# Reordering of the phase-1 schedule around the second tile's retrieval sum: stores and weight loads on the sync queue, bias spreading, evacuations and the fuse step

A Trainium2 kernel in raw Bass, reviewed for correctness before it was run.

## The reference

~~~python
import numpy as np
import jax
import jax.numpy as jnp
def _softmax(x, axis=-1):
    return jax.nn.softmax(x, axis=axis)
def _gelu(x):
    return jax.nn.gelu(x, approximate=True)
def _silu(x):
    return jax.nn.silu(x)
def _sigmoid(x):
    return jax.nn.sigmoid(x)
def _layernorm(x, axis=-1, eps=1e-05):
    m = jnp.mean(x, axis=axis, keepdims=True)
    v = jnp.var(x, axis=axis, keepdims=True)
    return (x - m) / jnp.sqrt(v + eps)
def _scatter_add(tgt, idx, src, axis=0):
    return tgt.at[idx].add(src)
def _segment_sum(src, seg, n):
    return jax.ops.segment_sum(src, seg, n)
kernel_name = 'mk_rec_standalone_d1_rec_r8_f955ca'
def setup_inputs(seed: int=0):
    np.random.seed(seed)
    _w = jnp.asarray
    def _rec_inputs():
        import jax
        import jax.numpy as jnp
        _rk = jax.random.key(seed)
        r_user_rep = -0.000928989 + 1.00043 * jax.random.normal(jax.random.fold_in(_rk, 1), (512, 512), jnp.float32)
        r_indices = jnp.stack([jax.random.randint(jax.random.fold_in(jax.random.fold_in(_rk, 2), 0), (512,), 55, 99965, jnp.int32), jax.random.randint(jax.random.fold_in(jax.random.fold_in(_rk, 2), 1), (512,), 48, 12496, jnp.int32), jax.random.randint(jax.random.fold_in(jax.random.fold_in(_rk, 2), 2), (512,), 45, 99915, jnp.int32), jax.random.randint(jax.random.fold_in(jax.random.fold_in(_rk, 2), 3), (512,), 60, 99946, jnp.int32), jax.random.randint(jax.random.fold_in(jax.random.fold_in(_rk, 2), 4), (512,), 7, 99948, jnp.int32), jax.random.randint(jax.random.fold_in(jax.random.fold_in(_rk, 2), 5), (512,), 33, 99999, jnp.int32), jax.random.randint(jax.random.fold_in(jax.random.fold_in(_rk, 2), 6), (512,), 75, 99987, jnp.int32), jax.random.randint(jax.random.fold_in(jax.random.fold_in(_rk, 2), 7), (512,), 20, 99950, jnp.int32), jax.random.randint(jax.random.fold_in(jax.random.fold_in(_rk, 2), 8), (512,), 14, 99970, jnp.int32), jax.random.randint(jax.random.fold_in(jax.random.fold_in(_rk, 2), 9), (512,), 36, 99989, jnp.int32), jax.random.randint(jax.random.fold_in(jax.random.fold_in(_rk, 2), 10), (512,), 4, 99993, jnp.int32), jax.random.randint(jax.random.fold_in(jax.random.fold_in(_rk, 2), 11), (512,), 56, 99973, jnp.int32), jax.random.randint(jax.random.fold_in(jax.random.fold_in(_rk, 2), 12), (512,), 15, 99974, jnp.int32), jax.random.randint(jax.random.fold_in(jax.random.fold_in(_rk, 2), 13), (512,), 97, 99986, jnp.int32), jax.random.randint(jax.random.fold_in(jax.random.fold_in(_rk, 2), 14), (512,), 23, 99998, jnp.int32), jax.random.randint(jax.random.fold_in(jax.random.fold_in(_rk, 2), 15), (512,), 57, 99994, jnp.int32), jax.random.randint(jax.random.fold_in(jax.random.fold_in(_rk, 2), 16), (512,), 6, 12495, jnp.int32), jax.random.randint(jax.random.fold_in(jax.random.fold_in(_rk, 2), 17), (512,), 1, 12469, jnp.int32), jax.random.randint(jax.random.fold_in(jax.random.fold_in(_rk, 2), 18), (512,), 24, 99879, jnp.int32), jax.random.randint(jax.random.fold_in(jax.random.fold_in(_rk, 2), 19), (512,), 200, 99973, jnp.int32), jax.random.randint(jax.random.fold_in(jax.random.fold_in(_rk, 2), 20), (512,), 89, 12495, jnp.int32), jax.random.randint(jax.random.fold_in(jax.random.fold_in(_rk, 2), 21), (512,), 68, 99881, jnp.int32), jax.random.randint(jax.random.fold_in(jax.random.fold_in(_rk, 2), 22), (512,), 2, 99901, jnp.int32), jax.random.randint(jax.random.fold_in(jax.random.fold_in(_rk, 2), 23), (512,), 74, 12479, jnp.int32), jax.random.randint(jax.random.fold_in(jax.random.fold_in(_rk, 2), 24), (512,), 53, 99950, jnp.int32), jax.random.randint(jax.random.fold_in(jax.random.fold_in(_rk, 2), 25), (512,), 69, 99982, jnp.int32), jax.random.randint(jax.random.fold_in(jax.random.fold_in(_rk, 2), 26), (512,), 175, 99910, jnp.int32), jax.random.randint(jax.random.fold_in(jax.random.fold_in(_rk, 2), 27), (512,), 135, 99953, jnp.int32), jax.random.randint(jax.random.fold_in(jax.random.fold_in(_rk, 2), 28), (512,), 19, 99994, jnp.int32), jax.random.randint(jax.random.fold_in(jax.random.fold_in(_rk, 2), 29), (512,), 122, 99955, jnp.int32), jax.random.randint(jax.random.fold_in(jax.random.fold_in(_rk, 2), 30), (512,), 8, 99927, jnp.int32), jax.random.randint(jax.random.fold_in(jax.random.fold_in(_rk, 2), 31), (512,), 13, 99979, jnp.int32), jax.random.randint(jax.random.fold_in(jax.random.fold_in(_rk, 2), 32), (512,), 120, 99930, jnp.int32), jax.random.randint(jax.random.fold_in(jax.random.fold_in(_rk, 2), 33), (512,), 5, 99972, jnp.int32), jax.random.randint(jax.random.fold_in(jax.random.fold_in(_rk, 2), 34), (512,), 81, 99879, jnp.int32), jax.random.randint(jax.random.fold_in(jax.random.fold_in(_rk, 2), 35), (512,), 2, 99958, jnp.int32), jax.random.randint(jax.random.fold_in(jax.random.fold_in(_rk, 2), 36), (512,), 2, 99998, jnp.int32), jax.random.randint(jax.random.fold_in(jax.random.fold_in(_rk, 2), 37), (512,), 57, 99983, jnp.int32), jax.random.randint(jax.random.fold_in(jax.random.fold_in(_rk, 2), 38), (512,), 63, 99987, jnp.int32), jax.random.randint(jax.random.fold_in(jax.random.fold_in(_rk, 2), 39), (512,), 35, 99956, jnp.int32), jax.random.randint(jax.random.fold_in(jax.random.fold_in(_rk, 2), 40), (512,), 1, 12490, jnp.int32), jax.random.randint(jax.random.fold_in(jax.random.fold_in(_rk, 2), 41), (512,), 27, 99969, jnp.int32), jax.random.randint(jax.random.fold_in(jax.random.fold_in(_rk, 2), 42), (512,), 0, 12495, jnp.int32), jax.random.randint(jax.random.fold_in(jax.random.fold_in(_rk, 2), 43), (512,), 25, 99926, jnp.int32), jax.random.randint(jax.random.fold_in(jax.random.fold_in(_rk, 2), 44), (512,), 28, 99839, jnp.int32), jax.random.randint(jax.random.fold_in(jax.random.fold_in(_rk, 2), 45), (512,), 5, 99986, jnp.int32), jax.random.randint(jax.random.fold_in(jax.random.fold_in(_rk, 2), 46), (512,), 20, 99986, jnp.int32), jax.random.randint(jax.random.fold_in(jax.random.fold_in(_rk, 2), 47), (512,), 4, 99981, jnp.int32), jax.random.randint(jax.random.fold_in(jax.random.fold_in(_rk, 2), 48), (512,), 55, 99954, jnp.int32), jax.random.randint(jax.random.fold_in(jax.random.fold_in(_rk, 2), 49), (512,), 21, 99978, jnp.int32)], axis=1)
        return (r_user_rep, r_indices)
    r_user_rep, r_indices = _rec_inputs()
    def _L0_rec_setup():
        import jax, jax.numpy as jnp
        import numpy as np
        key = jax.random.key(seed)
        ks = jax.random.split(key, 6)
        B, K, V, H = (256, 50, 12500, 512)
        return {'user_rep': jax.random.normal(ks[0], (B, H), dtype=jnp.float32), 'indices': jax.random.randint(ks[1], (B, K), 0, V, dtype=jnp.int64), 'item_embeddings': jax.random.normal(ks[2], (V, H), dtype=jnp.float32), 'W_fuse': jax.random.normal(ks[3], (2 * H, H), dtype=jnp.float32) * (1.0 / np.sqrt(2 * H)), 'b_fuse': jnp.zeros((H,), dtype=jnp.float32), 'W_proj': jax.random.normal(ks[4], (H, V), dtype=jnp.float32) * (1.0 / np.sqrt(H)), 'b_proj': jnp.zeros((V,), dtype=jnp.float32)}
    _L0_rec_all = _L0_rec_setup()
    _L0_rec_in = {k: v for k, v in _L0_rec_all.items() if k in ('item_embeddings', 'W_fuse', 'b_fuse', 'W_proj', 'b_proj')}
    del _L0_rec_all
    return {'r_user_rep': r_user_rep, 'r_indices': r_indices, 'L0_rec_item_embeddings': _L0_rec_in['item_embeddings'], 'L0_rec_W_fuse': _L0_rec_in['W_fuse'], 'L0_rec_b_fuse': _L0_rec_in['b_fuse'], 'L0_rec_W_proj': _L0_rec_in['W_proj'], 'L0_rec_b_proj': _L0_rec_in['b_proj']}
def reference(r_user_rep, r_indices, L0_rec_item_embeddings, L0_rec_W_fuse, L0_rec_b_fuse, L0_rec_W_proj, L0_rec_b_proj):
    import jax
    import jax.numpy as jnp
    def _L0_rec_ref(user_rep, indices, item_embeddings, W_fuse, b_fuse, W_proj, b_proj):
        import jax, jax.numpy as jnp
        import numpy as np
        retrieved = jnp.mean(item_embeddings[indices], axis=1)
        fused_input = jnp.concatenate([user_rep, retrieved], axis=1)
        fused_rep = fused_input @ W_fuse + b_fuse
        logits = fused_rep @ W_proj + b_proj
        return logits
    y = _L0_rec_ref(r_user_rep, r_indices, L0_rec_item_embeddings, L0_rec_W_fuse, L0_rec_b_fuse, L0_rec_W_proj, L0_rec_b_proj)
    return y
_drawn_inputs = setup_inputs
def setup_inputs(seed=0):
    import zlib
    import numpy as np
    out = dict(_drawn_inputs(seed))
    spreads = {'L0_rec_b_fuse': (0.0, 0.1), 'L0_rec_b_proj': (0.0, 0.1)}
    factors = {}
    for name, (base, spread) in spreads.items():
        noise = np.random.default_rng([zlib.crc32(name.encode()), seed]).standard_normal(out[name].shape)
        drawn = base * np.exp(spread * noise) if base else spread * noise
        out[name] = jnp.asarray(drawn.astype(out[name].dtype))
    for name, factor in factors.items():
        out[name] = (out[name] * factor).astype(out[name].dtype)
    return out
~~~

## The kernel before

This version passed the check below.

~~~python
from contextlib import ExitStack
import concourse.bass as bass
from concourse import mybir
P = 128
F32 = mybir.dt.float32
F32R = mybir.dt.float32r
I32 = mybir.dt.int32
ALU = mybir.AluOpType
ACT = mybir.ActivationFunctionType
AX_X = mybir.AxisListType.X
ACC_SLOTS = 5
LAPS = 2
TURN = LAPS * ACC_SLOTS
MIN_TURNS = 2
CHUNK = 500
RESIDENT = 8
EARLY = 3
LATE = 6
AHEAD = 2
ROUND_F32 = float(2 ** 23)
def retrieval_scores(nc, user, indices, table, w_fuse, b_fuse, w_proj, b_proj, out):
    B, H = user.shape
    K = indices.shape[1]
    V = table.shape[0]
    TILES = B // P
    HK = H // P
    CHUNKS = V // CHUNK
    LAST = V - 1
    PAD = (K + 7) // 8 * 8
    PAIRS = RESIDENT // 2
    PHASE1 = TILES * RESIDENT
    assert B % P == 0 and H % P == 0 and V % CHUNK == 0 and K % TURN == 0 and TILES == 4 and HK == 4
    assert LATE == RESIDENT - 2 and RESIDENT % 2 == 0 and (CHUNKS - 1) % RESIDENT == 0 and CHUNKS > 2 * RESIDENT
    idx_dram = indices.rearrange("(t p) k -> p t k", p=P)
    user_dram = user.rearrange("(t p) h -> p t h", p=P)
    wf_dram = w_fuse.rearrange("(s k p) n -> s p k n", s=2, p=P)
    bf_dram = b_fuse.rearrange("(k p) -> p k", p=P)
    wp_dram = w_proj.rearrange("(k p) v -> k p v", p=P)
    bp_dram = b_proj.rearrange("(a v) -> a v", a=1)
    out_dram = out.rearrange("(t p) v -> t p v", p=P)
    with ExitStack() as ctx:
        def sb(name, shape, dt=F32):
            return ctx.enter_context(nc.sbuf_tensor(name, shape, dt))
        def sem(name):
            return ctx.enter_context(nc.semaphore(name))
        w_hi = sb("w_hi", [P, RESIDENT, HK, CHUNK], F32R)
        w_lo = sb("w_lo", [P, RESIDENT, HK, CHUNK], F32R)
        w_raw = sb("w_raw", [P, 2, HK, CHUNK])
        f_hi = sb("f_hi", [P, TILES, HK, P], F32R)
        f_lo = sb("f_lo", [P, TILES, HK, P], F32R)
        acc = sb("acc", [P, 2, ACC_SLOTS, H])
        early = sb("early", [P, 2, HK, 512])
        user_t = early[:, 0, :, 0:B]
        wf_user = early[:, 1, :, 0:H]
        bias = early[:, :, :, :].rearrange("p a k n -> p (a k) n")
        bias_rows = bias[0:RESIDENT, RESIDENT - 1, 0:CHUNK]
        user_sb = acc[:, 1, 0:TILES, :]
        wf_ret = sb("wf_ret", [P, HK, H])
        ret_t = sb("ret_t", [P, HK, P])
        last_row = sb("last_row", [P, H])
        bf_col = sb("bf_col", [P, HK])
        out_sb = sb("out_sb", [P, TILES, CHUNK])
        key = out_sb[:, 0, 0:TILES * K].rearrange("p (t k) -> p t k", k=K)
        flags = out_sb[:, 1, 0:TILES * K].rearrange("p (t k) -> p t k", k=K)
        key_left = out_sb[:, 2, 0:2 * K].rearrange("p (a k) -> p a k", k=K)
        ones_row = out_sb[0:1, 3, 0:P]
        ident = sb("ident", [P, P])
        idx = sb("idx", [P, TILES, K], I32)
        key_sorted = sb("key_sorted", [P, PAD])
        rows = sb("rows", [P, TILES, PAD], I32)
        lap_rows = sb("lap_rows", [P, LAPS, ACC_SLOTS], I32)
        n_inner = sb("n_inner", [P, TILES])
        turns_f = sb("turns_f", [1, TILES])
        turns_i = sb("turns_i", [1, TILES], I32)
        n_left = sb("n_left", [P, TILES])
        banks = [ctx.enter_context(nc.psum_tensor(f"bank{i}", [P, 512], F32)) for i in range(8)]
        fused_ps = banks[0:HK]
        tr_ps = banks[4]
        pair_ps = banks[5:7]
        small_ps = banks[7]
        phase2_ps = fused_ps
        idx_landed = sem("idx_landed")
        user_landed = sem("user_landed")
        wf_user_landed = sem("wf_user_landed")
        wf_ret_landed = sem("wf_ret_landed")
        last_landed = sem("last_landed")
        last_spread = sem("last_spread")
        last_ready = sem("last_ready")
        bf_landed = sem("bf_landed")
        w_landed = [[sem(f"w_landed{e}_{k}") for k in range(HK)] for e in range(2)]
        bias_rows_landed = sem("bias_rows_landed")
        bias_spread = sem("bias_spread")
        bias_ready = sem("bias_ready")
        bias_landed = sem("bias_landed")
        out_stored = [sem(f"out_stored{t}") for t in range(TILES)]
        gathered = [[sem(f"gathered{t}_{s}") for s in range(ACC_SLOTS)] for t in range(TILES)]
        lap_rows_set = [sem(f"lap_rows_set{t}") for t in range(TILES)]
        sum_landed = sem("sum_landed")
        gathers_issued = sem("gathers_issued")
        pool_const = sem("pool_const")
        ident_ready = sem("ident_ready")
        ones_ready = sem("ones_ready")
        dve_step = sem("dve_step")
        rows_ready = sem("rows_ready")
        counted = sem("counted")
        counts_moved = sem("counts_moved")
        turns_ready = sem("turns_ready")
        turns_spread = sem("turns_spread")
        user_turned = sem("user_turned")
        user_t_ready = sem("user_t_ready")
        user_fused = sem("user_fused")
        summed = sem("summed")
        ret_turned = sem("ret_turned")
        ret_ready = sem("ret_ready")
        fused = sem("fused")
        f_hi_ready = sem("f_hi_ready")
        f_ready = sem("f_ready")
        hi_ready = sem("hi_ready")
        lo_ready = sem("lo_ready")
        projected = sem("projected")
        evacuated = sem("evacuated")
        def out_slot(t, c):
            return c % TILES if t == 0 else 2 * (t % 2) + c % 2
        def stored_before(t, e):
            return sum(out_slot(u, c) == (e if t == TILES else out_slot(t, e)) for u in range(t) for c in range(RESIDENT))
        def phase2_all(engine, ahead, body):
            step = ahead // 2
            for base in range(PAIRS, CHUNKS // 2, PAIRS):
                for a, b, d in ((0, PAIRS - step, step), (PAIRS - step, PAIRS, step - PAIRS)):
                    inside = min(b, (CHUNKS - 1) // 2 - step - base)
                    if inside > a:
                        with engine.Fori(a, inside) as j:
                            for e in range(2):
                                body(base + j, e, j, j + d)
                    for j in range(max(a, inside), b):
                        for e in range(2):
                            body(base + j, e, j, j + d if 2 * (base + j) + e + ahead < CHUNKS else None)
            body(CHUNKS // 2, 0, 0, None)
        def bias_ps(c):
            return pair_ps[c] if c < 2 else small_ps
        block = ctx.enter_context(nc.Block())
        @block.sync
        def _(sp):
            def load_unit(pair, e, k, wait=True):
                if wait:
                    sp.wait_ge(lo_ready, pair * (2 * HK) + (e - 2) * HK + k + 1)
                sp.dma_start(w_raw[:, e, k, :], wp_dram[k, :, bass.ds((2 * pair + e) * CHUNK, CHUNK)])\
                  .then_inc(w_landed[e][k], 16)
            def load_bias(c, slot):
                sp.dma_start(bias[:, bass.ds(slot, 1), 0:CHUNK],
                             bp_dram[:, bass.ds(c * CHUNK, CHUNK)].unsqueeze(1).to_broadcast([P, 1, CHUNK]))\
                  .then_inc(bias_landed, 16)
            def store(t, c, group, slot):
                sp.wait_ge(evacuated, group + 1)
                sp.dma_start(out_dram[t, :, bass.ds(c * CHUNK, CHUNK)], out_sb[:, slot, :])\
                  .then_inc(out_stored[slot], 16)
            def after_gather(lap, s):
                sp.wait_ge(gathered[0][s], 16 * (lap + 1))
            def load_wf_ret(k):
                sp.dma_start(wf_ret[:, k, :], wf_dram[1, :, k, :]).then_inc(wf_ret_landed, 16)
            sp.dma_start(idx[:], idx_dram).then_inc(idx_landed, 16)
            sp.dma_start(last_row[0:1, :], table[LAST:V, :]).then_inc(last_landed, 16)
            for k in range(HK):
                after_gather(0, k + 1)
                load_unit(0, 0, k, wait=False)
            for k in range(HK):
                after_gather(2 + k // 2, 2 * (k % 2))
                load_wf_ret(k)
            for c in range(1, EARLY + 2):
                if c == 2:
                    sp.wait_ge(user_fused, HK)
                    sp.dma_start(bias_rows, b_proj[0:RESIDENT * CHUNK].rearrange("(c n) -> c n", n=CHUNK))\
                      .then_inc(bias_rows_landed, 16)
                for k in range(HK):
                    load_unit(c // 2, c % 2, k, wait=c >= 2)
            def load_chunk(c):
                for k in range(HK):
                    load_unit(c // 2, c % 2, k)
            for c in range(EARLY + 2, LATE):
                load_chunk(c)
            for c in range(LATE - TILES):
                store(0, c, c, out_slot(0, c))
            sp.wait_ge(gathers_issued, 2)
            for c in range(LATE, RESIDENT):
                load_chunk(c)
                store(0, c - TILES, c - TILES, out_slot(0, c))
            for c in range(RESIDENT - TILES, RESIDENT):
                store(0, c, c, out_slot(0, c))
            for t in range(1, TILES - 1):
                with sp.Fori(0, PAIRS) as j:
                    for e in range(2):
                        store(t, 2 * j + e, t * RESIDENT + 2 * j + e, out_slot(t, e))
            for c in range(RESIDENT, RESIDENT + 2):
                load_chunk(c)
            t = TILES - 1
            for j in range(RESIDENT):
                store(t, j, t * RESIDENT + j, out_slot(t, j))
                load_unit(PAIRS + 1, j // HK, j % HK)
                if j < 2 + AHEAD:
                    if j:
                        sp.wait_ge(bias_landed, 16 * j)
                    load_bias(RESIDENT + j, j)
            def phase2(pair, e, ring, ring_ahead):
                c = 2 * pair + e
                for t in range(TILES):
                    store(t, c, TILES * c + t, t)
                    if ring_ahead is not None:
                        load_unit(pair + 1 + AHEAD // 2, e, t)
                        if t == 0:
                            sp.wait_ge(bias_landed, 16 * (c + AHEAD + 2 - RESIDENT))
                            load_bias(c + AHEAD + 2, 2 * ring_ahead + e)
            phase2_all(sp, AHEAD + 2, phase2)
            for t in range(TILES):
                sp.wait_ge(out_stored[t], 16 * (CHUNKS - RESIDENT + stored_before(TILES, t)))
        @block.gpsimd
        def _(pool):
            nc.gpsimd.memset(ident[:], 0.0).then_inc(pool_const, 1)
            nc.gpsimd.memset(ones_row, 1.0).then_inc(ones_ready, 1)
            pool.wait_ge(pool_const, 1)
            nc.gpsimd.affine_select(out=ident[:], in_=ident[:], compare_op=ALU.not_equal, fill=1.0, base=0,
                                    pattern=[[-1, P]], channel_multiplier=1).then_inc(ident_ready, 1)
            def gather(t, s, column, **how):
                return nc.gpsimd.indirect_dma_start(
                    out=acc[:, t % 2, s, :], out_offset=None, in_=table,
                    in_offset=bass.IndirectOffsetOnAxis(ap=column, axis=0), **how)
            for t in range(TILES):
                pool.wait_ge(rows_ready, 1 if t == 0 else PAD // 8 + t)
                if t == 1:
                    pool.wait_ge(user_turned, HK)
                if t >= 2:
                    pool.wait_ge(ret_turned, t - 1)
                for s in range(ACC_SLOTS):
                    gather(t, s, rows[:, t, s:s + 1]).then_inc(gathered[t][s], 16)
                if t == 0:
                    pool.wait_ge(rows_ready, 2)
                for s in range(ACC_SLOTS):
                    pool.wait_ge(gathered[t][s], 16)
                    gather(t, s, rows[:, t, ACC_SLOTS + s:ACC_SLOTS + s + 1], compute_op=ALU.add)\
                        .then_inc(gathered[t][s], 16)
                if t == 0:
                    pool.wait_ge(turns_ready, 1)
                    pool.wait_ge(rows_ready, PAD // 8)
                turns = pool.value_load(turns_i[0:1, t:t + 1], min_val=MIN_TURNS, max_val=K // TURN)
                with pool.Fori(1, turns) as turn:
                    for lap in range(LAPS):
                        first = (turn * LAPS + lap) * ACC_SLOTS
                        nc.gpsimd.tensor_copy(lap_rows[:, lap, :], rows[:, t, bass.ds(first, ACC_SLOTS)])\
                          .then_inc(lap_rows_set[t], 1)
                        pool.wait_ge(lap_rows_set[t], turn * LAPS + (lap + 1 - LAPS))
                        for s in range(ACC_SLOTS):
                            pool.wait_ge(gathered[t][s], turn * (16 * LAPS) + 16 * lap)
                            pool.sem_inc(sum_landed, 1)
                            gather(t, s, lap_rows[:, lap, s:s + 1], compute_op=ALU.add).then_inc(gathered[t][s], 16)
                pool.sem_inc(gathers_issued, 1)
        @block.scalar
        def _(act):
            def split_hi(pair, e, slot, free=None, units=range(HK)):
                for k in units:
                    act.wait_ge(w_landed[e][k], pair * 16 + 16)
                    if free is not None and k == 0:
                        act.wait_ge(projected, free)
                    nc.scalar.copy(w_hi[:, bass.ds(slot, 1), k, :], w_raw[:, e, k:k + 1, :]).then_inc(hi_ready, 1)
            act.dma_start(user_sb, user_dram).then_inc(user_landed, 16)
            act.dma_start(wf_user, wf_dram[0]).then_inc(wf_user_landed, 16)
            with nc.allow_non_contiguous_dma(reason="512 words, once"):
                act.dma_start(bf_col[:], bf_dram).then_inc(bf_landed, 16)
            for k in range(HK):
                act.wait_ge(user_turned, k + 1)
                nc.scalar.copy(user_t[:, k, :], banks[k][:, :]).then_inc(user_t_ready, 1)
            def spread_bias(c):
                act.wait_ge(bias_spread, c + 1)
                nc.scalar.copy(bias[:, c, 0:CHUNK], bias_ps(c)[:, 0:CHUNK]).then_inc(bias_ready, 1)
            def mean(t):
                act.wait_ge(ret_turned, t + 1)
                if t:
                    act.wait_ge(fused, HK * t)
                nc.scalar.mul(ret_t[:], tr_ps[:, :].rearrange("p (k n) -> p k n", k=HK), 1.0 / K)\
                  .then_inc(ret_ready, 1)
            def fused_hi(t, k):
                act.wait_ge(fused, HK * t + k + 1)
                nc.scalar.activation(f_hi[:, t, k, :], fused_ps[k][:, t * P:(t + 1) * P], ACT.Identity,
                                     bias=bf_col[:, k:k + 1]).then_inc(f_hi_ready, 1)
            act.wait_ge(last_spread, 1)
            nc.scalar.copy(last_row[:], pair_ps[0][:, :]).then_inc(last_ready, 1)
            split_hi(0, 0, 0)
            mean(0)
            act.wait_ge(bf_landed, 16)
            for k in range(HK):
                split_hi(0, 1, 1, units=(k,))
                fused_hi(0, k)
            for c in range(2):
                spread_bias(c)
            for c in range(2, LATE + 1):
                if c == LATE:
                    mean(1)
                split_hi(c // 2, c % 2, c)
                spread_bias(c)
            for k in range(HK):
                split_hi(LATE // 2, 1, LATE + 1, units=(k,))
                fused_hi(1, k)
            spread_bias(LATE + 1)
            for t in range(2, TILES):
                mean(t)
                for k in range(HK):
                    fused_hi(t, k)
            with act.Fori(0, PAIRS) as j:
                for e in range(2):
                    split_hi(j + PAIRS, e, 2 * j + e, 2 * j + (TILES - 1) * RESIDENT + e + 1)
            with act.Fori(0, PAIRS) as j:
                for e in range(2):
                    split_hi(j + 2 * PAIRS, e, 2 * j + e, j * (2 * TILES) + PHASE1 + TILES * (e + 1))
            split_hi(CHUNKS // 2, 0, 0, PHASE1 + TILES * RESIDENT + TILES)
        @block.vector
        def _(dve):
            steps = [0]
            def then(instruction):
                steps[0] += 1
                instruction.then_inc(dve_step, 1)
                dve.wait_ge(dve_step, steps[0])
            def split_lo(e, slot, k, count):
                dve.wait_ge(hi_ready, count)
                nc.vector.tensor_tensor(w_lo[:, bass.ds(slot, 1), k, :], w_raw[:, e, k:k + 1, :],
                                        w_hi[:, bass.ds(slot, 1), k, :].bitcast(F32), ALU.subtract)\
                  .then_inc(lo_ready, 1)
            def sort(t):
                src = key[:, t, :]
                for n in range(PAD // 8):
                    top = key_sorted[:, 8 * n:8 * n + 8]
                    then(nc.vector.max(top, src))
                    if t == 0:
                        nc.vector.tensor_scalar(rows[:, t, 8 * n:8 * n + 8], top, -1.0, float(LAST),
                                                ALU.mult, ALU.add).then_inc(rows_ready, 1)
                    if n < PAD // 8 - 1:
                        rest = key_left[:, n % 2, :]
                        then(nc.vector.match_replace(out=rest, in_to_replace=top, in_values=src, imm_value=0.0))
                        src = rest
                if t:
                    nc.vector.tensor_scalar(rows[:, t, :], key_sorted[:], -1.0, float(LAST), ALU.mult, ALU.add)\
                      .then_inc(rows_ready, 1)
                dve.wait_ge(rows_ready, PAD // 8 + t)
            dve.wait_ge(idx_landed, 16)
            then(nc.vector.tensor_scalar(key, idx[:], 0.0, float(V), ALU.is_lt, ALU.mult))
            then(nc.vector.tensor_tensor(key, key, idx[:], ALU.add))
            then(nc.vector.tensor_scalar(key, key, 0.0, float(LAST), ALU.max, ALU.min))
            then(nc.vector.tensor_scalar(key, key, -1.0, float(LAST), ALU.mult, ALU.add))
            sort(0)
            then(nc.vector.tensor_scalar(flags, key, 0.0, None, ALU.is_gt))
            nc.vector.tensor_reduce(n_inner[:], flags, AX_X, ALU.add).then_inc(counted, 1)
            dve.wait_ge(counts_moved, 1)
            then(nc.vector.tensor_reduce(turns_f[:], small_ps[0:1, :].rearrange("a (t p) -> a t p", p=P), AX_X, ALU.max))
            then(nc.vector.tensor_scalar(turns_f[:], turns_f[:], float(TURN * MIN_TURNS), 1.0 / TURN,
                                         ALU.max, ALU.mult))
            then(nc.vector.tensor_scalar(turns_f[:], turns_f[:], 0.5 - 0.5 / TURN, ROUND_F32, ALU.add, ALU.add))
            then(nc.vector.tensor_scalar(turns_f[:], turns_f[:], ROUND_F32, None, ALU.subtract))
            nc.vector.tensor_copy(turns_i[:], turns_f[:]).then_inc(turns_ready, 1)
            dve.wait_ge(turns_spread, 1)
            then(nc.vector.tensor_scalar(n_left[:], small_ps[:, 0:TILES], -float(TURN), float(K),
                                         ALU.mult, ALU.add))
            def split_chunk(c):
                for k in range(HK):
                    split_lo(c % 2, c, k, HK * c + k + 1)
            for t in range(1, TILES):
                sort(t)
            split_chunk(0)
            def add_up(t, slots):
                if 0 in slots:
                    add_up.turns = dve.value_load(turns_i[0:1, t:t + 1], min_val=MIN_TURNS, max_val=K // TURN)
                    if t == 0:
                        dve.wait_ge(last_ready, 1)
                total = acc[:, t % 2, 0, :]
                for s in slots:
                    dve.wait_ge(gathered[t][s], add_up.turns * (16 * LAPS))
                    if s == 0:
                        then(nc.vector.scalar_tensor_tensor(total, last_row[:], n_left[:, t:t + 1], total,
                                                            ALU.mult, ALU.add))
                    elif s < ACC_SLOTS - 1:
                        then(nc.vector.tensor_tensor(total, total, acc[:, t % 2, s, :], ALU.add))
                    else:
                        nc.vector.tensor_tensor(total, total, acc[:, t % 2, s, :], ALU.add).then_inc(summed, 1)
            def fused_lo(t, k):
                dve.wait_ge(f_hi_ready, HK * t + k + 1)
                nc.vector.scalar_tensor_tensor(f_lo[:, t, k, :], fused_ps[k][:, t * P:(t + 1) * P],
                                               bf_col[:, k:k + 1], f_hi[:, t, k, :].bitcast(F32),
                                               ALU.add, ALU.subtract).then_inc(f_ready, 1)
            def evacuate(ps, group, slot, bias_slot, stored=None):
                dve.wait_ge(projected, group + 1)
                if stored is not None:
                    dve.wait_ge(out_stored[slot], stored)
                nc.vector.tensor_tensor(out_sb[:, slot:slot + 1, :], ps[:, 0:CHUNK].unsqueeze(1),
                                        bias[:, bass.ds(bias_slot, 1), 0:CHUNK], ALU.add).then_inc(evacuated, 1)
            def evacuate_first(c):
                dve.wait_ge(bias_ready, c + 1)
                evacuate(pair_ps[c % 2], c, out_slot(0, c), c, 16 * (c // TILES) if c >= TILES else None)
            def evacuate_pair(t, j, parts=(0, 1)):
                for e in parts:
                    evacuate(pair_ps[e], t * RESIDENT + 2 * j + e, out_slot(t, e), 2 * j + e,
                             16 * (stored_before(t, e) + j))
            add_up(0, range(ACC_SLOTS))
            dve.wait_ge(bf_landed, 16)
            for k in range(HK):
                split_lo(1, 1, k, HK + k + 1)
                fused_lo(0, k)
            split_chunk(2)
            for c in range(LATE - 1):
                evacuate_first(c)
                if c + EARLY < LATE:
                    split_chunk(c + EARLY)
            add_up(1, range(ACC_SLOTS - 1))
            evacuate_first(LATE - 1)
            add_up(1, range(ACC_SLOTS - 1, ACC_SLOTS))
            split_chunk(LATE)
            for k in range(HK):
                split_lo(1, LATE + 1, k, HK * (LATE + 1) + k + 1)
                fused_lo(1, k)
            for c in range(LATE, RESIDENT):
                evacuate_first(c)
            for t in range(1, TILES - 1):
                with dve.Fori(0, PAIRS - 2) as j:
                    evacuate_pair(t, j)
                add_up(t + 1, range(2))
                evacuate_pair(t, PAIRS - 2, (0,))
                add_up(t + 1, range(2, ACC_SLOTS))
                evacuate_pair(t, PAIRS - 2, (1,))
                evacuate_pair(t, PAIRS - 1, (0,))
                for k in range(HK):
                    fused_lo(t + 1, k)
                evacuate_pair(t, PAIRS - 1, (1,))
            for j in range(RESIDENT):
                evacuate_pair(TILES - 1, j // 2, (j % 2,))
                split_lo(j // HK, j // HK, j % HK, HK * RESIDENT + j + 1)
            def phase2(pair, e, ring, ring_ahead):
                c = 2 * pair + e
                dve.wait_ge(bias_landed, 16 * (c - RESIDENT + 1))
                for t in range(TILES):
                    evacuate(phase2_ps[t], TILES * c + t, t, 2 * ring + e,
                             16 * (c - RESIDENT + stored_before(TILES, t)))
                    if ring_ahead is not None:
                        split_lo(e, 2 * ring_ahead + e, t, HK * (c + AHEAD) + t + 1)
            phase2_all(dve, AHEAD, phase2)
        @block.tensor
        def _(pe):
            pe.wait_ge(ident_ready, 1)
            pe.wait_ge(user_landed, 16)
            for k in range(HK):
                for t in range(TILES):
                    m = nc.tensor.transpose(banks[k][:, t * P:(t + 1) * P], user_sb[:, t, k * P:(k + 1) * P], ident[:])
                m.then_inc(user_turned, 1)
            pe.wait_ge(counted, 1)
            for t in range(TILES):
                m = nc.tensor.matmul(small_ps[0:1, t * P:(t + 1) * P], n_inner[:, t:t + 1], ident[:],
                                     start=True, stop=True)
            m.then_inc(counts_moved, 1)
            pe.wait_ge(ones_ready, 1)
            pe.wait_ge(turns_ready, 1)
            nc.tensor.matmul(small_ps[:, 0:TILES], ones_row, turns_f[:], start=True, stop=True).then_inc(turns_spread, 1)
            pe.wait_ge(last_landed, 16)
            nc.tensor.matmul(pair_ps[0][:, :], ones_row, last_row[0:1, :], start=True, stop=True)\
              .then_inc(last_spread, 1)
            pe.wait_ge(user_t_ready, HK)
            pe.wait_ge(gathered[0][0], 16 * LAPS)
            pe.wait_ge(wf_user_landed, 16)
            for n in range(HK):
                for k in range(HK):
                    m = nc.tensor.matmul(fused_ps[n][:, :], wf_user[:, k, n * P:(n + 1) * P], user_t[:, k, :],
                                         start=(k == 0), stop=(k == HK - 1))
                m.then_inc(user_fused, 1)
            def spread_bias(c):
                if c == 0:
                    pe.wait_ge(bias_rows_landed, 16)
                if c > 2:
                    pe.wait_ge(bias_ready, c)
                nc.tensor.matmul(bias_ps(c)[:, 0:CHUNK], ident[0:RESIDENT, c:c + 1].to_broadcast([RESIDENT, P]),
                                 bias_rows, start=True, stop=True).then_inc(bias_spread, 1)
            def turn_sum(t):
                pe.wait_ge(summed, t + 1)
                if t:
                    pe.wait_ge(ret_ready, t)
                for k in range(HK):
                    m = nc.tensor.transpose(tr_ps[:, k * P:(k + 1) * P], acc[:, t % 2, 0, k * P:(k + 1) * P], ident[:])
                m.then_inc(ret_turned, 1)
            def fuse(t):
                pe.wait_ge(ret_ready, t + 1)
                if t == 0:
                    pe.wait_ge(wf_ret_landed, 16 * HK)
                for n in range(HK):
                    for k in range(HK):
                        m = nc.tensor.matmul(fused_ps[n][:, t * P:(t + 1) * P], wf_ret[:, k, n * P:(n + 1) * P],
                                             ret_t[:, k, :], start=False, stop=(k == HK - 1), skip_group_check=True)
                    m.then_inc(fused, 1)
            def project(t, slot, ps, free=None):
                if free is not None:
                    pe.wait_ge(evacuated, free)
                for k in range(HK):
                    hi, lo = w_hi[:, bass.ds(slot, 1), k, :], w_lo[:, bass.ds(slot, 1), k, :]
                    for f, w, first in ((f_hi, hi, k == 0), (f_hi, lo, False), (f_lo, hi, False)):
                        m = nc.tensor.matmul(ps[:, 0:CHUNK].unsqueeze(1), f[:, t, k, :], w, start=first,
                                             stop=(f is f_lo and k == HK - 1))
                m.then_inc(projected, 1)
            def project_pair(t, j, parts=(0, 1)):
                for e in parts:
                    first = t == 0 and type(j) is int and j == 0
                    project(t, 2 * j + e, pair_ps[e], None if first else t * RESIDENT + 2 * j + e - 1)
            turn_sum(0)
            fuse(0)
            for c in range(2):
                spread_bias(c)
            pe.wait_ge(f_ready, HK)
            for c in range(RESIDENT):
                if c == LATE:
                    turn_sum(1)
                    fuse(1)
                if 2 <= c + 1 < RESIDENT:
                    spread_bias(c + 1)
                if c < 2:
                    pe.wait_ge(bias_ready, c + 1)
                pe.wait_ge(lo_ready, HK * (c + 1))
                project_pair(0, c // 2, (c % 2,))
            for t in range(1, TILES):
                pe.wait_ge(f_ready, HK * (t + 1))
                with pe.Fori(0, PAIRS - 1) as j:
                    project_pair(t, j)
                if t == TILES - 1:
                    project_pair(t, PAIRS - 1)
                else:
                    turn_sum(t + 1)
                    project_pair(t, PAIRS - 1, (0,))
                    fuse(t + 1)
                    project_pair(t, PAIRS - 1, (1,))
            def phase2(c, slot):
                pe.wait_ge(lo_ready, HK * (c + 1))
                for t in range(TILES):
                    project(t, slot, phase2_ps[t], TILES * c + t - TILES + 1)
            for base in range(RESIDENT, CHUNKS - 1, RESIDENT):
                with pe.Fori(0, RESIDENT) as j:
                    phase2(base + j, j)
            phase2(CHUNKS - 1, 0)
_INS = ["r_user_rep", "r_indices", "L0_rec_item_embeddings", "L0_rec_W_fuse", "L0_rec_b_fuse", "L0_rec_W_proj",
        "L0_rec_b_proj"]
def kernel(**inputs):
    import numpy as np
    import concourse.bacc as bacc
    from concourse.bass_utils import run_bass_kernel_spmd
    nc = bacc.Bacc("TRN2", target_bir_lowering=False, num_devices=1, dynamic_dma_scratch_size=8192)
    arrays, args = {}, []
    for name in _INS:
        a = np.ascontiguousarray(inputs[name])
        arrays[name] = a
        args.append(nc.dram_tensor(name, a.shape, mybir.dt.from_np(a.dtype), kind="ExternalInput").ap())
    shape = (inputs["r_user_rep"].shape[0], inputs["L0_rec_W_proj"].shape[1])
    args.append(nc.dram_tensor("logits", shape, F32, kind="ExternalOutput").ap())
    retrieval_scores(nc, *args)
    r = run_bass_kernel_spmd(nc, [arrays], core_ids=[0])
    return r.results[0]["logits"]
~~~

## The change

The change regroups phase-1 work so that the gathers of the later tiles meet less competing DMA traffic and tile 1's sum is formed without a break. Logit stores of tile 0 now begin after tile 1's gathers have been issued, and the loads of chunks 8 and 9 wait until all four tiles' gathers have been issued. The vector engine sums tile 1 in one go after four evacuations, and the spreading of bias row 7 on the tensor engine moves ahead of tile 1's transpose and fuse. The arithmetic and all buffers stay as they were.

~~~diff
--- before.py
+++ after.py
@@ -29,9 +29,9 @@
     PAD = (K + 7) // 8 * 8
     PAIRS = RESIDENT // 2
     PHASE1 = TILES * RESIDENT
     assert B % P == 0 and H % P == 0 and V % CHUNK == 0 and K % TURN == 0 and TILES == 4 and HK == 4
-    assert LATE == RESIDENT - 2 and RESIDENT % 2 == 0 and (CHUNKS - 1) % RESIDENT == 0 and CHUNKS > 2 * RESIDENT
+    assert LATE == RESIDENT - 2 == TILES + 2 and LATE - EARLY <= TILES and RESIDENT % 2 == 0 and (CHUNKS - 1) % RESIDENT == 0 and CHUNKS > 2 * RESIDENT
     idx_dram = indices.rearrange("(t p) k -> p t k", p=P)
     user_dram = user.rearrange("(t p) h -> p t h", p=P)
     wf_dram = w_fuse.rearrange("(s k p) n -> s p k n", s=2, p=P)
     bf_dram = b_fuse.rearrange("(k p) -> p k", p=P)
@@ -177,22 +177,24 @@
                 for k in range(HK):
                     load_unit(c // 2, c % 2, k)
             for c in range(EARLY + 2, LATE):
                 load_chunk(c)
-            for c in range(LATE - TILES):
-                store(0, c, c, out_slot(0, c))
             sp.wait_ge(gathers_issued, 2)
             for c in range(LATE, RESIDENT):
+                store(0, c - LATE, c - LATE, out_slot(0, c - LATE))
                 load_chunk(c)
-                store(0, c - TILES, c - TILES, out_slot(0, c))
-            for c in range(RESIDENT - TILES, RESIDENT):
+            for c in range(RESIDENT - LATE, RESIDENT):
                 store(0, c, c, out_slot(0, c))
-            for t in range(1, TILES - 1):
-                with sp.Fori(0, PAIRS) as j:
+            def store_tile(t, a, b):
+                with sp.Fori(a, b) as j:
                     for e in range(2):
                         store(t, 2 * j + e, t * RESIDENT + 2 * j + e, out_slot(t, e))
+            store_tile(1, 0, PAIRS)
+            store_tile(2, 0, PAIRS - 2)
+            sp.wait_ge(gathers_issued, TILES)
             for c in range(RESIDENT, RESIDENT + 2):
                 load_chunk(c)
+            store_tile(2, PAIRS - 2, PAIRS)
             t = TILES - 1
             for j in range(RESIDENT):
                 store(t, j, t * RESIDENT + j, out_slot(t, j))
                 load_unit(PAIRS + 1, j // HK, j % HK)
@@ -289,13 +291,14 @@
                 split_hi(0, 1, 1, units=(k,))
                 fused_hi(0, k)
             for c in range(2):
                 spread_bias(c)
-            for c in range(2, LATE + 1):
-                if c == LATE:
-                    mean(1)
+            for c in range(2, LATE):
                 split_hi(c // 2, c % 2, c)
                 spread_bias(c)
+            spread_bias(LATE)
+            mean(1)
+            split_hi(LATE // 2, 0, LATE)
             for k in range(HK):
                 split_hi(LATE // 2, 1, LATE + 1, units=(k,))
                 fused_hi(1, k)
             spread_bias(LATE + 1)
@@ -400,16 +403,16 @@
             for k in range(HK):
                 split_lo(1, 1, k, HK + k + 1)
                 fused_lo(0, k)
             split_chunk(2)
-            for c in range(LATE - 1):
+            for c in range(TILES):
                 evacuate_first(c)
                 if c + EARLY < LATE:
                     split_chunk(c + EARLY)
-            add_up(1, range(ACC_SLOTS - 1))
-            evacuate_first(LATE - 1)
-            add_up(1, range(ACC_SLOTS - 1, ACC_SLOTS))
+            add_up(1, range(ACC_SLOTS))
+            evacuate_first(TILES)
             split_chunk(LATE)
+            evacuate_first(TILES + 1)
             for k in range(HK):
                 split_lo(1, LATE + 1, k, HK * (LATE + 1) + k + 1)
                 fused_lo(1, k)
             for c in range(LATE, RESIDENT):
@@ -505,13 +508,13 @@
             for c in range(2):
                 spread_bias(c)
             pe.wait_ge(f_ready, HK)
             for c in range(RESIDENT):
+                if 2 <= c + 1 < RESIDENT:
+                    spread_bias(c + 1)
                 if c == LATE:
                     turn_sum(1)
                     fuse(1)
-                if 2 <= c + 1 < RESIDENT:
-                    spread_bias(c + 1)
                 if c < 2:
                     pe.wait_ge(bias_ready, c + 1)
                 pe.wait_ge(lo_ready, HK * (c + 1))
                 project_pair(0, c // 2, (c % 2,))
~~~

## The check

The check is the build for the chip, then a run in the instruction-level simulator with its race detector on. The run must end, and the outputs must be finite and agree with the reference within bounds. The ways it can end:

A. it passes
B. a data race: two accesses to the same memory (SBUF, PSUM or DRAM) that nothing orders, a PSUM bank conflict among them
C. a semaphore race: a wait that different increments can meet, or an increment or clear that is not ordered with a wait and can change what the wait sees
D. deadlock or hang: instructions wait on each other for ever, whether the build finds the cycle, the simulator stops, or the run times out
E. NaN or inf turns up in an output or on the way
F. wrong values: finite, but they differ from the reference by more than the check allows
G. a read of memory that was never written or still holds another tile's data, or an access out of bounds
H. the build refuses the kernel: no space, an operand or instruction that the hardware rules do not allow, or a check of the builder such as low-precision accumulation
I. the chip stops the program with an error

## The review, before the run

The constants are TILES=4, HK=4, RESIDENT=8, LATE=6, EARLY=3, PAIRS=4, CHUNKS=25. The new assert holds: 6 == 6 == 6, and 3 <= 4.

**Deadlock in the reordered prefix (least trusted place).** Each engine's order through chunks 3 to 7 was walked.
- DVE runs evac 0, split 3, evac 1, split 4, evac 2, split 5, evac 3, `add_up(1, range(ACC_SLOTS))`, evac 4, split 6, evac 5, split 7 interleaved with `fused_lo(1, k)`, evac 6, evac 7.
- SP loads chunk 5 (lo_ready 13..16, the split of chunk 3) and waits for `gathers_issued` 2. It then does store 0, chunk 6 (lo_ready 17..20), store 1, chunk 7 (21..24) and stores 2 to 7.
- Evac 4 needs `out_stored[0]` ≥ 16. Store 0 needs evac 0 and Pool's issue of tiles 0 and 1, and sits behind load 5 and so behind split 3, already done. Pool's tile 1 needs `rows_ready` and `user_turned`, never a store.
- Evac 5 needs store 1, which sits behind load 6 and so behind split 4, already done. Evac 6 needs store 2, behind load 7 and so behind split 5, already done.
- ACT's `spread_bias(6)` needs bias_spread 7, which PE issues at c=5 once bias_ready is 6. PE at c=6 issues `spread_bias(7)` after bias_ready 7, which ACT gives before `mean(1)`. The two therefore do not wait on each other.
- `turn_sum(1)` needs summed 2, and DVE's add_up(1) comes before anything that depends on chunk 6. `mean(1)` then permits `fuse(1)` and ACT's split of chunk 6. lo_ready 28 lets PE project chunk 6, with evacuated ≥ 5 met by evac 4.
- Project 7 needs evacuated ≥ 6, and evac 5 precedes split 7 on DVE.

**Later SP wait.** `sp.wait_ge(gathers_issued, TILES)` is reachable, since Pool increments it once per tile, four in all. Tile 3's gathers need `ret_turned` 2, given at PE's c=6. Evac of tile 2, j=3 needs stores of groups 20 and 21, which follow this wait and loads 8 and 9. Those loads need lo_ready 25..32, complete before tile 1's evacuations. No cycle.

**Counts.** Stores stay in group order 0..7, 8..15, 16..19, 20..23, and DVE evacuates in that order, so `evacuated >= group + 1` names the right group. hi_ready, lo_ready, bias_ready and f_hi_ready keep their increment order. `split_hi(LATE // 2, 0, LATE)` waits for 64 on `w_landed[0][k]`, met by chunks 0, 2, 4, 6. Chunk 8 gives 80, as before.

**Reuse of out_sb.** Evac 4..7 wait for one earlier store on their slot. Tile 1 waits for 16·(2+j) on slots 2 and 3, and tile 2 for 16·(2+j) on slots 0 and 1. The aliases key, flags, key_left and ones_row are all dead before their first evacuation. No two stores on one semaphore overlap.

**w_raw.** Chunk c+2 waits for the lo split of chunk c, which waited for the hi split, so both readers are finished.

**bias and bias_rows.** `bias_rows` lies in slot 7. ACT writes slot 7 only after bias_spread 8, when PE has made its last read. Slot 6 is written before evac 6 by bias_ready 7.

**PSUM.** `small_ps` is rewritten for row 7 only after ACT has read row 6 (`pe.wait_ge(bias_ready, c)`). `tr_ps` is guarded by ret_ready 1. Tile 1's fuse into banks 0 to 3 follows f_ready 4, and its readers wait per bank on `fused`. `pair_ps` is guarded by `evacuated >= c-1`.

**acc.** `add_up.turns` is set because the range contains slot 0. Tile 3 overwrites half 1 only after ret_turned 2. Adds still go in slot order, with a step wait between dependent ones, so the numerics are unchanged.

**Build.** `Fori(2, 4)` with the same kind of body already occurs in SP's `phase2_all`. Shapes and dtypes are untouched, and no semaphore or buffer is added.

Every suspicion is closed by a wait.

Chances: A 94%, B 1.5%, C 1%, D 2%, E 0.2%, F 0.5%, G 0.3%, H 0.4%, I 0.1%.

Forecast: A

## The result

The version passed the check.

## An earlier try

An earlier version of this change deadlocked:

~~~text
DeadlockException: Deadlock detected!
simulate(): machine quiescent with 13 timeline(s) still parked — deadlock:
  core 0 I-1334: parked on SemWait { wait: SyncWait { sync_type: semaphore, id: 163, ant_name: Some("ret_turned"), wait_mode: sem_ge_imm, wait_value: Some(2), wait_reg: None }, receive_overhead_ns: 8 }
  core 0 I-136: parked on SemWait { wait: SyncWait { sync_type: semaphore, id: 171, ant_name: Some("evacuated"), wait_mode: sem_ge_imm, wait_value: Some(6), wait_reg: None }, receive_overhead_ns: 0 }
  core 0 I-1552: parked on SemWait { wait: SyncWait { sync_type: semaphore, id: 163, ant_name: Some("ret_turned"), wait_mode: sem_ge_imm, wait_value: Some(2), wait_reg: None }, receive_overhead_ns: 4 }
  core 0 I-2059: parked on SemWait { wait: SyncWait { sync_type: semaphore, id: 168, ant_name: Some("hi_ready"), wait_mode: sem_ge_imm, wait_value: Some(25), wait_reg: None }, receive_overhead_ns: 7 }
  core 0 I-2061: parked on DeviceAcquire { device: Engine { engine: DVE, component: WAIT_STAGE }, role: OTHER, parts: DeviceParts { mask: 65535, mode: 0 } }
[cut]
~~~

From that version to this one:

~~~diff
--- before.py
+++ after.py
@@ -292,11 +292,12 @@
                 fused_hi(0, k)
             for c in range(2):
                 spread_bias(c)
-            for c in range(2, LATE + 1):
-                if c == LATE:
-                    mean(1)
+            for c in range(2, LATE):
                 split_hi(c // 2, c % 2, c)
                 spread_bias(c)
+            spread_bias(LATE)
+            mean(1)
+            split_hi(LATE // 2, 0, LATE)
             for k in range(HK):
                 split_hi(LATE // 2, 1, LATE + 1, units=(k,))
                 fused_hi(1, k)
~~~

## Which parts matter

Each of these was run through the same check:

- the change without its part at lines 33 to 33 (from `assert LATE == RESIDENT - 2 and RESIDENT % 2 == 0 and (CHUNKS - 1) % R`) of the kernel before: passed the check
- the change without its part at lines 181 to 195 (from `for c in range(LATE - TILES):`) of the kernel before: passed the check
- the change without its part at lines 293 to 298 (from `for c in range(2, LATE + 1):`) of the kernel before: deadlocked ("DeadlockException: Deadlock detected! / simulate(): machine quiescent with 13 timeline(s) still parked — deadlock: /   core 0 I-1334: parked on SemWait { wait: SyncWait { sync_type: semaphore, id: 163, ant_name: Some("ret_turned"), wait_mode: sem_ge_imm, wait_value: Some(2), wait_reg: None }, receive_overhead_ns: 8 }")

## Why

**The cross between the tensor engine and the scalar engine.** The tensor engine's new order at c = 6 is `spread_bias(7)`, then `turn_sum(1)`, then `fuse(1)`. `spread_bias(7)` begins with `pe.wait_ge(bias_ready, c)`, a wait for 7. The seventh `bias_ready` increment is the scalar engine's copy in its own `spread_bias(6)`.

The passing version puts `spread_bias(LATE)` before `mean(1)` on the scalar engine. Its `spread_bias(6)` needs only `bias_spread` 7, which the tensor engine gives at c = 5. So `bias_ready` 7 arrives, `turn_sum(1)` raises `ret_turned` to 2, and `mean(1)` proceeds.

**The slip that breaks it.** The earlier try had the same code except that the scalar engine kept its old order: `mean(1)`, `split_hi` of chunk 6, `spread_bias(6)`.
- On the tensor engine, the wait for `bias_ready` 7 stands before `turn_sum(1)`.
- On the scalar engine, the wait for `ret_turned` 2 stands before `spread_bias(6)`.
- Each engine therefore holds, behind its own wait, the increment the other needs.

The printed lines fit this.
- Two timelines wait for `ret_turned` 2. By count these are `mean(1)` and Pool's `pool.wait_ge(ret_turned, t - 1)` at t = 3. The log does not say which is which.
- `hi_ready` 25 is HK·6 + 0 + 1, the vector engine's first low split of chunk 6. The increment lies behind `mean(1)`.
- `evacuated` 6 fits the sync queue's store of group 5. On the vector engine that evacuation follows `split_chunk(LATE)`.

The tensor engine's own wait is not in the printed part of the log; it is inferred from the code. The run without the part at lines 293 to 298 is that same code, so it repeats the finding and is not independent evidence.

**The output slots.** On the vector engine `evacuate_first(TILES)` waits for one store on slot 0, and it stands before `split_chunk(LATE)`. On the sync queue store 0 precedes the load of chunk 6. That load waits for `lo_ready` 17 to 20, the split of chunk 4. The load of chunk 7 waits for 21 to 24, the split of chunk 5. Both splits are done in the `range(TILES)` loop.

By reading, placing the load of chunk 8 before store 0 would close a cycle. It waits for `lo_ready` from 25, the split of chunk 6, which stands behind evacuation 4 (not run).

**The second gather wait.** `sp.wait_ge(gathers_issued, TILES)` needs four increments, and Pool gives one per tile. Pool's tile 3 needs `ret_turned` 2, given at the tensor engine's c = 6, and no store. Tile 2's last pair of evacuations needs the stores of groups 20 and 21 behind this wait, but nothing before the wait needs those evacuations.

**The banks touched by the reorder.** `small_ps` takes row 7 only after `bias_ready` 7, so row 6 has been read. `tr_ps` takes tile 1 only after `ret_ready` 1. The vector engine still adds tile 1's slots in slot order, so the sums keep their rounding.

**What is not settled.** The runs without the sync-queue part and without the assert both passed, so neither on its own is needed to pass this check. The vector-engine part and the tensor-engine part were not left out separately (not run). By reading, the new scalar order also works with the old tensor order, because `spread_bias(6)` is issued at c = 5 in both. Whether the regrouping saves time is not shown.

## On a chip

No run on a chip is shown. The Trainium skill's page "PSUM — Partial Sum Buffer" says that two engines on one bank and quadrant at once raise an error and spoil data; the code orders the reused `small_ps`, `tr_ps` and `pair_ps` by semaphore waits, so reading finds no such overlap. How the chip's real DMA and engine timing suits the new order, and whether it is faster, rests on nothing shown.

## The review in hindsight

The review was right, and the deciding step is the one that the earlier try bears out: "PE at c=6 issues `spread_bias(7)` after bias_ready 7, which ACT gives before `mean(1)`. The two therefore do not wait on each other." It reached this by walking both engines' orders with real counts. The earlier try differs from the passing version at exactly that point.

It also named the right region as the least trusted, the reordered prefix through chunks 3 to 7. The load thresholds (13..16, 17..20, 21..24), the `evacuated` thresholds of 5 and 6 for projecting chunks 6 and 7, and the groups 20 and 21 behind the later wait all check out against the code.

No real flaw was found. The forecast of 94 percent for a pass left 2 percent for a deadlock, the failure that one block in the old order does produce.

## What to carry to other kernels

When one engine's producing step moves ahead of another wait, list for both engines which waits stand before which increments. Two engines that hand results to each other in both directions must not each place a wait on the other ahead of the increment that the other's wait needs: here, moving the tensor engine's bias spread ahead of the sum's transpose needed the scalar engine's copy moved ahead of its mean. Count the threshold of each wait and find the exact increment that meets it, then look at what stands before that increment on its own engine.
